# A change to a kernel

A Trainium2 kernel in raw Bass. Each change is traced through the code before it is run; then its result is given, and at the end why.

## The inputs

The reference program's inputs, by name, type and shape:

~~~text
x: float32 [8, 256, 128]
cond_256: float32 [8, 32]
L0_cond_rms_w: float32 [128]
L0_cond_wg_W: float32 [128, 8]
L0_cond_wg_b: float32 [8]
L0_cond_gg_W: float32 [32, 8]
L0_cond_gg_b: float32 [8]
L0_cond_W1: float32 [8, 128, 256]
L0_cond_b1: float32 [8, 256]
L0_cond_W2: float32 [8, 256, 256]
L0_cond_b2: float32 [8, 256]
L0_cond_W3: float32 [8, 256, 128]
L0_cond_b3: float32 [8, 128]
L1_cond_q_right: float32 [4, 32]
L1_cond_spectral_gate: float32 [1, 1, 1, 32]
~~~

## The kernel

This version passes the check below.

~~~python
from contextlib import ExitStack
import concourse.bass as bass
from concourse import mybir
F32 = mybir.dt.float32
F16 = mybir.dt.float16
I32 = mybir.dt.int32
ALU = mybir.AluOpType
ACT = mybir.ActivationFunctionType
X_AXIS = mybir.AxisListType.X
P = 128
BATCH, SEQ, H = 8, 256, 128
TOKENS = BATCH * SEQ
COLS = TOKENS // P
E, M, G = 8, 256, 32
TOP_K = 2
PAIRS = TOP_K * COLS
MC = M // P
UNROLL = 6
NOW = 3
NUM_TILES = (TOP_K * TOKENS + E * (P - 1)) // P
TABLE = NUM_TILES + 1
QUAT = 4
QD = H // QUAT
CHUNKS = 4
CPC = COLS // CHUNKS
LAST_PARTS = [(0, 4), (4, 8), (8, 12), (12, 14), (14, 16)]
ACT_SQUARES = 1
X_BANKS = [0, 1, 6, 7]
ROT_BANKS = [6, 7, 0, 1]
MASK = -3.0e38
HOT_PARTS = 8
DVE_PARTS = 5
PART = PAIRS // HOT_PARTS
GATHERS_AHEAD = 7
EPS_RMS = 1e-6
EPS_QUAT = 1e-8
LEFT_PIECES = [(0, 4, 4, 0, True, 1), (1, 1, 3, 1, True, -1), (5, 5, 3, 0, False, 1),
               (7, 2, 2, 2, True, 1), (14, 1, 1, 1, True, 1), (11, 2, 2, 1, True, -1), (6, 1, 1, 3, True, -1)]
RIGHT_PIECES = [(0, 4, 4, 0, True, 1), (1, 1, 3, 1, True, -1), (5, 5, 3, 0, False, 1),
                (7, 2, 2, 2, True, -1), (14, 1, 1, 1, True, -1), (11, 2, 2, 1, True, 1), (6, 1, 1, 3, True, 1)]
B1_AT = 0
W1_AT = B1_AT + MC
B2_AT = W1_AT + M
W2_AT = B2_AT + MC
EARLY_COLS = W2_AT + MC * M
W3_AT, B3_AT = 0, MC * H
LATE_COLS = B3_AT + H
EXPERT_COLS = EARLY_COLS + LATE_COLS
FIRST_STEADY = UNROLL - 2
LAST_STEP = NUM_TILES
STEADY_TRIPS = (NUM_TILES - 2 - FIRST_STEADY) // UNROLL
PEEL_AFTER = FIRST_STEADY + STEADY_TRIPS * UNROLL
ROWS = -(-NUM_TILES // UNROLL)
LOOP_WARM_UPS = 20
WARM_UPS = 16
def live(t):
    return not isinstance(t, int) or 0 <= t < NUM_TILES
def transposes_last(i):
    return isinstance(i, int) and i < 2
def wait_count(engine, semaphore, count):
    if isinstance(count, int) and count <= 0:
        return
    engine.wait_ge(semaphore, count)
def moe_rotation(nc, x, cond, rms_w, wg_w, wg_b, gg_w, gg_b, w1, b1, w2, b2, w3, b3,
                 q_right, gate, out):
    y_rows = nc.dram_tensor("y_rows", (TOP_K * TOKENS + TABLE * P, H), F32, kind="Internal").ap()
    with ExitStack() as ctx:
        def sb(name, shape, dt=F32):
            return ctx.enter_context(nc.sbuf_tensor(name, shape, dt))
        def ps(name, shape):
            return ctx.enter_context(nc.psum_tensor(name, shape, F32))
        def sem(name):
            return ctx.enter_context(nc.semaphore(name))
        x_sb = sb("x_sb", [P, COLS, H])
        w3_sb = sb("w3_sb", [P, E * MC, H])
        b12_sb = sb("b12_sb", [2 * E * MC, P])
        b3_sb = sb("b3_sb", [E, H])
        rms_sb = sb("rms_sb", [H, 1])
        wg_sb = sb("wg_sb", [H, E])
        gate_b_sb = sb("gate_b_sb", [1, 2, E])
        gg_sb = sb("gg_sb", [G, E])
        cond_t = sb("cond_t", [G, BATCH])
        qr_t = sb("qr_t", [QD, QUAT])
        gate_t = sb("gate_t", [QD, 1])
        ident = sb("ident", [P, P])
        before = sb("before", [P, P], F16)
        ones16 = sb("ones16", [P, P], F16)
        ones_row = sb("ones_row", [1, P])
        lane_i = sb("lane_i", [P, P], I32)
        lane16 = sb("lane16", [P, P], F16)
        rev_e_i = sb("rev_e_i", [P, E], I32)
        rev_e = sb("rev_e", [P, E])
        minus16 = sb("minus16", [P, P], F16)
        token1_i = sb("token1_i", [P, COLS], I32)
        token1 = sb("token1", [P, COLS])
        spare_i = sb("spare_i", [P, TABLE], I32)
        spare = sb("spare", [P, TABLE])
        tiles_i = sb("tiles_i", [1, ROWS * UNROLL], I32)
        tiles_f = sb("tiles_f", [1, ROWS * UNROLL])
        zeros_e = sb("zeros_e", [P, E])
        x_sq = sb("x_sq", [P, COLS, H])
        x_t = sb("x_t", [H, COLS, P])
        wg_rms = sb("wg_rms", [H, E])
        cond_rep = sb("cond_rep", [G, BATCH, COLS])
        var = sb("var", [P, COLS])
        rms = sb("rms", [P, COLS])
        rstd = sb("rstd", [P, COLS])
        logits = sb("logits", [P, COLS, E])
        best = sb("best", [P, TOP_K, COLS])
        rest = sb("rest", [P, COLS, E])
        scaled_bias = sb("scaled_bias", [P, COLS, E])
        off_best = sb("off_best", [P, COLS, E])
        best_off = sb("best_off", [P, TOP_K, COLS])
        shifted = sb("shifted", [P, COLS, E])
        shifted_best = sb("shifted_best", [P, TOP_K, COLS])
        exp_best = sb("exp_best", [P, TOP_K, COLS])
        expv = sb("expv", [P, COLS, E])
        row_sum = sb("row_sum", [P, COLS])
        weight = sb("weight", [P, TOP_K, COLS])
        key = sb("key", [P, COLS, E])
        key_max = sb("key_max", [P, COLS])
        chosen = sb("chosen", [P, TOP_K, COLS, E])
        picks = sb("picks", [P, E, COLS], F16)
        picks_before = sb("picks_before", [P, E * COLS + 1], F16)
        zeros16 = sb("zeros16", [P, E * COLS], F16)
        count_up = sb("count_up", [P, E], I32)
        tile_count = sb("tile_count", [P, E], I32)
        tile_bound = sb("tile_bound", [P, E + 1])
        position = sb("position", [P, E, COLS])
        pos_chosen = sb("pos_chosen", [P, TOP_K, COLS, E])
        slot_i = sb("slot_i", [P, PAIRS], I32)
        lane_of_i = sb("lane_of_i", [P, PAIRS], I32)
        tile_of_i = sb("tile_of_i", [P, PAIRS], I32)
        neg_lane = sb("neg_lane", [P, PAIRS])
        lane_off = sb("lane_off", [P, PAIRS - DVE_PARTS * PART, P], F16)
        lane_hot = sb("lane_hot", [P, PAIRS, P], F16)
        tile_is = sb("tile_is", [P, PAIRS, TABLE], F16)
        tile_hot = sb("tile_hot", [P, PAIRS, TABLE], F16)
        second = sb("second", [P, TABLE])
        filled = sb("filled", [P, TABLE])
        is_second = sb("is_second", [P, TABLE])
        is_unused = sb("is_unused", [P, TABLE])
        row_1 = sb("row_1", [P, TABLE])
        gather_f = sb("gather_f", [P, TABLE])
        gather_row = sb("gather_row", [P, TABLE], I32)
        scatter_row = sb("scatter_row", [P, TABLE], I32)
        ended = sb("ended", [1, ROWS * UNROLL, E])
        expert_f = sb("expert_f", [1, ROWS * UNROLL])
        tile_col = sb("tile_col", [1, ROWS * UNROLL], I32)
        warm = sb("warm", [P, 1])
        q_sq = sb("q_sq", [QD, BATCH + QUAT])
        q_norm = sb("q_norm", [QD, 2])
        q_root = sb("q_root", [QD, 2])
        q_inv = sb("q_inv", [QD, 2])
        gate_inv = sb("gate_inv", [QD, 1])
        left = sb("left", [QD, QUAT * QUAT])
        right_t = sb("right_t", [QD, QUAT * QUAT])
        lr_prod = sb("lr_prod", [QD, QUAT, QUAT, QUAT])
        lr_sum = sb("lr_sum", [QD, QUAT, QUAT])
        coef = sb("coef", [QD, QUAT, QUAT])
        rot0 = sb("rot0", [H, H])
        rot = sb("rot", [H, H])
        w3_t = sb("w3_t", [H, E * MC, P])
        b3_t = sb("b3_t", [H, E])
        b3_cols = sb("b3_cols", [H, E, P])
        experts = sb("experts", [P, E, EXPERT_COLS])
        early_now = sb("early_now", [P, NOW, EARLY_COLS])
        late_now = sb("late_now", [P, UNROLL, LATE_COLS])
        x_g = sb("x_g", [P, UNROLL, H])
        x_gt = sb("x_gt", [H, P])
        h1_t = sb("h1_t", [P, 2, MC, P])
        h2_t = sb("h2_t", [P, MC, P])
        y = sb("y", [P, UNROLL, H])
        y_back = sb("y_back", [P, TOP_K, COLS, H])
        weight_diag = sb("weight_diag", [P, COLS, P])
        out_sb = sb("out_sb", [P, COLS, H])
        bank = [ps(f"bank{n}", [P, 512]) for n in range(8)]
        s_x = [sem(f"x_loaded{g}") for g in range(CHUNKS)]
        s_router_in, s_quat_in = sem("router_weights_loaded"), sem("quaternions_loaded")
        s_bias_in, s_b3_in = sem("gate_biases_loaded"), sem("b3_loaded")
        s_w12, s_w3, s_b12 = sem("w1_w2_loaded"), sem("w3_loaded"), sem("b1_b2_loaded")
        s_b12tp, s_b12t = sem("b1_b2_transposed"), sem("b1_b2_placed")
        s_const = sem("constants_made")
        s_pool = sem("pool_steps")
        s_signed = sem("quaternion_signs_placed")
        s_sq = sem("x_squared")
        s_tr = sem("x_transposed")
        s_xt = sem("x_t_copied")
        s_wgr = sem("wg_rms_made")
        s_bias = sem("gate_bias_done")
        s_logit = sem("logits_done")
        s_var, s_rms, s_qn, s_qroot = sem("var_made"), sem("rms_made"), sem("q_norm_made"), sem("q_root_made")
        s_shift, s_exp, s_weight = sem("logits_shifted"), sem("exp_made"), sem("weights_made")
        s_pick = sem("picks_made")
        s_rank, s_count = sem("ranks_done"), sem("picks_counted")
        s_dve = sem("router_steps")
        s_slot, s_lane_hot, s_tile_is, s_tile_hot = (sem("slots_made"), sem("lanes_one_hot"), sem("tiles_compared"),
                                                     sem("tiles_one_hot"))
        s_neg_lane, s_lane_off, s_act_hot = sem("lanes_negated"), sem("lanes_subtracted"), sem("last_lanes_one_hot")
        s_inv = sem("slots_inverted")
        s_tables, s_row = sem("tables_made"), sem("tile_rows_made")
        s_rot = sem("rotation_made")
        s_w3tp, s_w3t = sem("w3_transposed"), sem("w3_t_copied")
        s_w3rp, s_w3r = sem("w3_rotated"), sem("w3_rot_copied")
        s_b3tp, s_b3t, s_b3rp, s_b3r = sem("b3_transposed"), sem("b3_spread"), sem("b3_rotated"), sem("b3_rows_copied")
        s_gather = [sem(f"gathered{n}") for n in range(UNROLL)]
        s_early, s_late = sem("early_weights_fetched"), sem("late_weights_fetched")
        s_t0, s_xgt = sem("tile_transposed"), sem("tile_t_copied")
        s_l1, s_h1t = sem("layer1_done"), sem("h1_ready")
        s_l2, s_h2t = sem("layer2_half_done"), sem("h2_half_ready")
        s_l3, s_y = sem("layer3_done"), sem("y_ready")
        s_scatter = [sem(f"scattered{n}") for n in range(UNROLL)]
        s_back = [[sem(f"y{k}_loaded{g}") for g in range(len(LAST_PARTS))] for k in range(TOP_K)]
        s_diag, s_first, s_out, s_store = (sem("weight_diagonals_made"), sem("first_choice_added"), sem("out_made"),
                                           sem("stored"))
        block = ctx.enter_context(nc.Block())
        x_rows = x.rearrange("b s h -> (b s) h")
        x_pc = x_rows.rearrange("(p c) h -> p c h", c=COLS)
        out_pc = out.rearrange("b s h -> (b s) h").rearrange("(p c) h -> p c h", c=COLS)
        def chunk(g):
            return slice(g * CPC, (g + 1) * CPC)
        def out_psum(g, c):
            at = (c - LAST_PARTS[g][0]) * H
            return bank[(7 + g) % 8][:, at:at + H]
        @block.sync
        def _(sp):
            def load_x(g):
                sp.dma_start(x_sb[:, chunk(g), :], x_pc[:, chunk(g), :]).then_inc(s_x[g], 16)
            for g in range(CHUNKS):
                load_x(g)
            sp.dma_start(cond_t[:, :], cond.rearrange("b g -> g b"),
                         allow_slow_non_contiguous=True).then_inc(s_quat_in, 16)
            sp.dma_start(qr_t[:, :], q_right.rearrange("q d -> d q"),
                         allow_slow_non_contiguous=True).then_inc(s_quat_in, 16)
            sp.dma_start(gate_t[:, :], gate.rearrange("a b c d -> d (a b c)")).then_inc(s_quat_in, 16)
            sp.dma_start(gg_sb[:, :], gg_w).then_inc(s_bias_in, 16)
            sp.dma_start(gate_b_sb[:, 0, :], wg_b.rearrange("(a e) -> a e", a=1)).then_inc(s_bias_in, 16)
            sp.dma_start(gate_b_sb[:, 1, :], gg_b.rearrange("(a e) -> a e", a=1)).then_inc(s_bias_in, 16)
            sp.dma_start(b3_sb[:, :], b3).then_inc(s_b3_in, 16)
            for layer, b in enumerate((b1, b2)):
                sp.dma_start(b12_sb[layer * E * MC:(layer + 1) * E * MC, :],
                             b.rearrange("e (c p) -> (e c) p", p=P)).then_inc(s_b12, 16)
            sp.dma_start(w3_sb[:, :, :], w3.rearrange("e (c p) h -> p (e c) h", p=P)).then_inc(s_w3, 16)
            sp.dma_start(experts[:, :, W1_AT:W1_AT + M], w1.rearrange("e h m -> h e m")).then_inc(s_w12, 16)
            for c in range(MC):
                at = W2_AT + c * M
                sp.dma_start(experts[:, :, at:at + M],
                             w2[:, c * P:(c + 1) * P, :].rearrange("e p m -> p e m")).then_inc(s_w12, 16)
            for n in range(UNROLL):
                sp.wait_ge(s_scatter[n], 16 * len(range(n, NUM_TILES, UNROLL)))
            y_pc = y_rows[0:TOP_K * TOKENS, :].rearrange("(k p c) h -> p k c h", k=TOP_K, c=COLS)
            for g, (a, b) in enumerate(LAST_PARTS):
                for k in range(TOP_K):
                    sp.dma_start(y_back[:, k, a:b, :], y_pc[:, k, a:b, :]).then_inc(s_back[k][g], 16)
            for g, (a, b) in enumerate(LAST_PARTS):
                sp.wait_ge(s_out, g + 1)
                sp.dma_start(out_pc[:, a:b, :], out_sb[:, a:b, :]).then_inc(s_store, 16)
            sp.wait_ge(s_store, 16 * len(LAST_PARTS))
        @block.gpsimd
        def _(pool):
            pool.memset(ident[:, :], 0.0).then_inc(s_pool, 1)
            pool.wait_ge(s_pool, 1)
            pool.affine_select(out=ident[:, :], in_=ident[:, :], compare_op=ALU.not_equal, fill=1.0,
                               base=0, pattern=[[-1, P]], channel_multiplier=1).then_inc(s_const, 1)
            pool.wait_ge(s_quat_in, 16 * 3)
            pool.tensor_copy(cond_rep[:, :, :], cond_t[:, :].unsqueeze(2).to_broadcast([G, BATCH, COLS]))
            pool.memset(ones_row[:, :], 1.0).then_inc(s_const, 1)
            for table, q, pieces in ((left, cond_t, LEFT_PIECES), (right_t, qr_t, RIGHT_PIECES)):
                for first, stride, count, component, moves, sign in pieces:
                    source = q[:, component:component + count] if moves else \
                        q[:, component:component + 1].to_broadcast([QD, count])
                    last = pool.tensor_scalar(table[:, first:first + stride * (count - 1) + 1:stride], source,
                                              float(sign), None, ALU.mult)
            last.then_inc(s_signed, 1)
            pool.iota(rev_e_i[:, :], pattern=[[-1, E]], base=E, channel_multiplier=0)
            pool.memset(before[:, :], 1.0).then_inc(s_pool, 1)
            pool.wait_ge(s_pool, 2)
            pool.tensor_copy(rev_e[:, :], rev_e_i[:, :]).then_inc(s_const, 1)
            pool.affine_select(out=before[:, :], in_=before[:, :], compare_op=ALU.is_ge, fill=0.0,
                               base=-1, pattern=[[1, P]], channel_multiplier=-1)
            pool.memset(ones16[:, :], 1.0)
            pool.memset(minus16[:, :], -1.0)
            pool.memset(zeros16[:, :], 0.0)
            pool.memset(zeros_e[:, :], 0.0)
            pool.memset(picks_before[:, 0:1], 0.0)
            pool.memset(tile_bound[:, 0:1], 0.0)
            pool.iota(lane_i[:, :], pattern=[[1, P]], base=0, channel_multiplier=0)
            pool.iota(token1_i[:, :], pattern=[[1, COLS]], base=1, channel_multiplier=COLS)
            pool.iota(tiles_i[:, :], pattern=[[1, ROWS * UNROLL]], base=0, channel_multiplier=0)
            pool.iota(spare_i[:, :], pattern=[[P, TABLE]], base=TOP_K * TOKENS + 1,
                      channel_multiplier=1).then_inc(s_pool, 1)
            pool.wait_ge(s_pool, 3)
            pool.tensor_copy(lane16[:, :], lane_i[:, :])
            pool.tensor_copy(token1[:, :], token1_i[:, :])
            pool.tensor_copy(tiles_f[:, :], tiles_i[:, :])
            pool.tensor_copy(spare[:, :], spare_i[:, :]).then_inc(s_const, 1)
            for k in range(TOP_K):
                pairs = slice(k * COLS, (k + 1) * COLS)
                pool.wait_ge(s_tile_is, k + 1)
                pool.tensor_tensor(tile_hot[:, pairs, :], tile_is[:, pairs, :],
                                   token1[:, :].unsqueeze(2).to_broadcast([P, COLS, TABLE]),
                                   ALU.mult).then_inc(s_tile_hot, 1)
            def gather(t):
                wait_count(pool, s_t0, t - UNROLL + 1)
                pool.indirect_dma_start(
                    out=x_g[:, t % UNROLL, :], out_offset=None, in_=x_rows,
                    in_offset=bass.IndirectOffsetOnAxis(ap=gather_row[:, t:t + 1], axis=0),
                ).then_inc(s_gather[t % UNROLL], 16)
            def scatter(t):
                pool.wait_ge(s_y, t + 1)
                pool.indirect_dma_start(
                    out=y_rows, out_offset=bass.IndirectOffsetOnAxis(ap=scatter_row[:, t:t + 1], axis=0),
                    in_=y[:, t % UNROLL, :], in_offset=None,
                ).then_inc(s_scatter[t % UNROLL], 16)
            pool.wait_ge(s_tables, 1)
            for t in range(NUM_TILES + GATHERS_AHEAD):
                if t < NUM_TILES:
                    gather(t)
                if t == 0:
                    pool.wait_ge(s_tables, 3)
                if t >= GATHERS_AHEAD:
                    scatter(t - GATHERS_AHEAD)
        @block.scalar
        def _(act):
            act.dma_start(wg_sb[:, :], wg_w).then_inc(s_router_in, 16)
            act.dma_start(rms_sb[:, :], rms_w.rearrange("(h a) -> h a", a=1)).then_inc(s_router_in, 16)
            act.wait_ge(s_const, 1)
            act.activation(warm[:, :], ident[:, 0:1], ACT.Sqrt)
            for g in range(CHUNKS):
                if g < ACT_SQUARES:
                    act.wait_ge(s_x[g], 16)
                    act.activation(x_sq[:, chunk(g), :], x_sb[:, chunk(g), :], ACT.Square).then_inc(s_sq, 1)
                act.wait_ge(s_tr, g + 1)
                act.activation(x_t[:, chunk(g), :], bank[X_BANKS[g]][:, :], ACT.Copy).then_inc(s_xt, 1)
            act.wait_ge(s_var, 1)
            act.activation(rms[:, :], var[:, :], ACT.Sqrt).then_inc(s_rms, 1)
            act.wait_ge(s_qn, 1)
            act.activation(q_root[:, :], q_norm[:, :], ACT.Sqrt).then_inc(s_qroot, 1)
            act.wait_ge(s_b12tp, 1)
            for layer, at in enumerate((B1_AT, B2_AT)):
                act.activation(experts[:, :, at:at + MC],
                               bank[0][:, layer * E * MC:(layer + 1) * E * MC].rearrange("p (e c) -> p e c", c=MC),
                               ACT.Copy).then_inc(s_b12t, 1)
            act.wait_ge(s_b3tp, 1)
            act.activation(b3_t[:, :], bank[1][:, 0:E], ACT.Copy).then_inc(s_b3t, 1)
            act.wait_ge(s_b3t, 1)
            act.activation(b3_cols[:, :, :], b3_t[:, :].unsqueeze(2).to_broadcast([H, E, P]),
                           ACT.Copy).then_inc(s_b3t, 1)
            for g in range(CHUNKS):
                act.wait_ge(s_w3tp, g + 1)
                act.activation(w3_t[:, chunk(g), :], bank[6 + g % 2][:, :], ACT.Copy).then_inc(s_w3t, 1)
            act.wait_ge(s_shift, 2)
            act.activation(expv[:, :, :], shifted[:, :, :], ACT.Exp)
            act.activation(exp_best[:, :, :], shifted_best[:, :, :], ACT.Exp).then_inc(s_exp, 1)
            for g in range(CHUNKS):
                act.wait_ge(s_w3rp, g + 1)
                at = EARLY_COLS + W3_AT
                act.activation(experts[:, g * E // CHUNKS:(g + 1) * E // CHUNKS, at:at + MC * H],
                               bank[ROT_BANKS[g]][:, :].rearrange("p (e n) -> p e n", n=MC * H),
                               ACT.Copy).then_inc(s_w3r, 1)
            act.wait_ge(s_neg_lane, 1)
            for n in range(DVE_PARTS, HOT_PARTS):
                for k in range(n * PART, (n + 1) * PART):
                    last = act.activation(lane_off[:, k - DVE_PARTS * PART, :], lane16[:, :], ACT.Abs,
                                          bias=neg_lane[:, k:k + 1])
                last.then_inc(s_lane_off, 1)
                act.wait_ge(s_lane_off, n - DVE_PARTS + 1)
                act.activation(lane_hot[:, n * PART:(n + 1) * PART, :],
                               lane_off[:, (n - DVE_PARTS) * PART:(n - DVE_PARTS + 1) * PART, :],
                               ACT.Relu, scale=-1.0, bias=1.0).then_inc(s_act_hot, 1)
            for g in range(2):
                act.wait_ge(s_b3rp, g + 1)
                at = EARLY_COLS + B3_AT
                act.activation(experts[:, 4 * g:4 * g + 4, at:at + H],
                               bank[ROT_BANKS[g]][:, :].rearrange("p (e h) -> p e h", h=H), ACT.Copy).then_inc(s_b3r, 1)
            def relu1(t, u):
                act.wait_ge(s_l1, t + 1)
                for c in range(MC):
                    last = act.activation(h1_t[:, u % 2, c, :], bank[1 + u % 2][:, c * P:(c + 1) * P], ACT.Relu,
                                          bias=early_now[:, u % NOW, B1_AT + c:B1_AT + c + 1])
                last.then_inc(s_h1t, 1)
            def copy_tile_t(t, u):
                act.wait_ge(s_t0, t + 1)
                act.activation(x_gt[:, :], bank[0][:, 0:P], ACT.Copy).then_inc(s_xgt, 1)
            def relu2(t, u):
                for c in range(MC):
                    act.wait_ge(s_l2, t * MC + (c + 1))
                    act.activation(h2_t[:, c, :], bank[3 + c][:, 0:P], ACT.Relu,
                                   bias=early_now[:, u % NOW, B2_AT + c:B2_AT + c + 1]).then_inc(s_h2t, 1)
            def step(i, u):
                if live(i + 1):
                    relu1(i + 1, u + 1)
                if live(i + 2) and not transposes_last(i):
                    copy_tile_t(i + 2, u + 2)
                if live(i):
                    relu2(i, u)
                if live(i + 2) and transposes_last(i):
                    copy_tile_t(i + 2, u + 2)
            for i in range(-2, FIRST_STEADY):
                step(i, i)
            with act.Fori(0, STEADY_TRIPS) as n:
                for u in range(FIRST_STEADY, FIRST_STEADY + UNROLL):
                    step(n * UNROLL + u, u)
            for i in range(PEEL_AFTER, LAST_STEP + 1):
                step(i, i)
        @block.vector
        def _(dve):
            steps = [0]
            def step(instruction, filler=None):
                steps[0] += 1
                instruction.then_inc(s_dve, 1)
                if filler is not None:
                    filler()
                dve.wait_ge(s_dve, steps[0])
            def over_e(ap):
                return ap.unsqueeze(2).to_broadcast([P, COLS, E])
            dve.wait_ge(s_router_in, 16 * 2)
            dve.tensor_scalar(wg_rms[:, :], wg_sb[:, :], rms_sb[:, :], None, ALU.mult).then_inc(s_wgr, 1)
            for g in range(CHUNKS):
                if g >= ACT_SQUARES:
                    dve.wait_ge(s_x[g], 16)
                    dve.tensor_tensor(x_sq[:, chunk(g), :], x_sb[:, chunk(g), :], x_sb[:, chunk(g), :],
                                      ALU.mult).then_inc(s_sq, 1)
                dve.wait_ge(s_sq, g + 1)
                last = dve.tensor_reduce(var[:, chunk(g)], x_sq[:, chunk(g), :], X_AXIS, ALU.add)
            step(last)
            dve.tensor_scalar(var[:, :], var[:, :], 1.0 / H, EPS_RMS, ALU.mult, ALU.add).then_inc(s_var, 1)
            dve.wait_ge(s_quat_in, 16 * 3)
            dve.tensor_tensor(q_sq[:, 0:BATCH], cond_t[:, :], cond_t[:, :], ALU.mult)
            step(dve.tensor_tensor(q_sq[:, BATCH:], qr_t[:, :], qr_t[:, :], ALU.mult))
            dve.tensor_reduce(q_norm[:, 0:1], q_sq[:, 0:BATCH], X_AXIS, ALU.add)
            step(dve.tensor_reduce(q_norm[:, 1:2], q_sq[:, BATCH:], X_AXIS, ALU.add))
            dve.tensor_scalar(q_norm[:, :], q_norm[:, :], EPS_QUAT, None, ALU.add).then_inc(s_qn, 1)
            dve.wait_ge(s_rms, 1)
            dve.wait_ge(s_bias, 1)
            step(dve.tensor_tensor(scaled_bias[:, :, :], bank[3][:, 0:E].unsqueeze(1).to_broadcast([P, COLS, E]),
                                   over_e(rms[:, :]), ALU.mult))
            dve.wait_ge(s_logit, 1)
            step(dve.tensor_tensor(logits[:, :, :], bank[2][:, 0:P].rearrange("p (c e) -> p c e", e=E),
                                   scaled_bias[:, :, :], ALU.add))
            dve.wait_ge(s_const, 3)
            rev = rev_e[:, :].unsqueeze(1).to_broadcast([P, COLS, E])
            def pick(k, source, fillers):
                step(dve.tensor_reduce(best[:, k, :], source[:, :, :], X_AXIS, ALU.max), fillers[0])
                step(dve.tensor_tensor(key[:, :, :], source[:, :, :], over_e(best[:, k, :]), ALU.is_equal), fillers[1])
                step(dve.tensor_tensor(key[:, :, :], key[:, :, :], rev, ALU.mult), fillers[2])
                step(dve.tensor_reduce(key_max[:, :], key[:, :, :], X_AXIS, ALU.max), fillers[3])
                step(dve.tensor_tensor(chosen[:, k, :, :], rev, over_e(key_max[:, :]), ALU.is_equal), fillers[4])
            def spread(j):
                return dve.tensor_tensor(rot0[QD * j:QD * (j + 1), :].rearrange("p (i d) -> p i d", i=QUAT),
                                         ident[0:QD, 0:QD].unsqueeze(1).to_broadcast([QD, QUAT, QD]),
                                         coef[:, j, :].unsqueeze(2).to_broadcast([QD, QUAT, QD]), ALU.mult)
            def quaternion_product():
                dve.wait_ge(s_signed, 1)
                dve.tensor_tensor(
                    lr_prod[:, :, :, :],
                    left[:, :].rearrange("d (i k) -> d i k", k=QUAT).unsqueeze(1).to_broadcast([QD, QUAT, QUAT, QUAT]),
                    right_t[:, :].rearrange("d (j k) -> d j k", k=QUAT).unsqueeze(2).to_broadcast([QD, QUAT, QUAT, QUAT]),
                    ALU.mult)
            def invert_norms():
                dve.wait_ge(s_qroot, 1)
                dve.reciprocal(q_inv[:, :], q_root[:, :])
            pick(0, logits, [
                lambda: dve.reciprocal(rstd[:, :], rms[:, :]),
                lambda: dve.tensor_tensor(off_best[:, :, :], logits[:, :, :], over_e(best[:, 0, :]), ALU.subtract),
                lambda: (invert_norms(), quaternion_product()),
                lambda: dve.tensor_tensor(shifted[:, :, :], off_best[:, :, :], over_e(rstd[:, :]),
                                          ALU.mult).then_inc(s_shift, 1),
                lambda: (dve.tensor_reduce(lr_sum[:, :, :], lr_prod[:, :, :, :], X_AXIS, ALU.add),
                         dve.tensor_tensor(gate_inv[:, :], q_inv[:, 1:2], gate_t[:, :], ALU.mult))])
            step(dve.scalar_tensor_tensor(out=rest[:, :, :], in0=chosen[:, 0, :, :], scalar=MASK,
                                          in1=logits[:, :, :], op0=ALU.mult, op1=ALU.add))
            pick(1, rest, [
                lambda: dve.tensor_scalar(coef[:, :, :], lr_sum[:, :, :], q_inv[:, 0:1], gate_inv[:, :],
                                          ALU.mult, ALU.mult),
                lambda: dve.tensor_tensor(best_off[:, :, :], best[:, :, :],
                                          best[:, 0, :].unsqueeze(1).to_broadcast([P, TOP_K, COLS]), ALU.subtract),
                lambda: (spread(0), spread(1)),
                lambda: dve.tensor_tensor(shifted_best[:, :, :], best_off[:, :, :],
                                          rstd[:, :].unsqueeze(1).to_broadcast([P, TOP_K, COLS]),
                                          ALU.mult).then_inc(s_shift, 1),
                lambda: (spread(2), spread(3))])
            step(dve.tensor_tensor(picks[:, :, :].rearrange("p e c -> p c e"), chosen[:, 0, :, :],
                                   chosen[:, 1, :, :], ALU.add))
            dve.wait_ge(s_const, 4)
            dve.tensor_tensor_scan(picks_before[:, 1:], picks[:, :, :].rearrange("p e c -> p (e c)"),
                                   zeros16[:, :], 0.0, ALU.add, ALU.add).then_inc(s_pick, 1)
            dve.tensor_tensor(rot[:, :], rot0[:, :], ident[:, :], ALU.add).then_inc(s_rot, 1)
            dve.wait_ge(s_count, 1)
            step(dve.tensor_scalar(count_up[:, :], bank[4][:, 0:E], float(P - 1), None, ALU.add))
            step(dve.tensor_scalar(tile_count[:, :], count_up[:, :], P.bit_length() - 1, None, ALU.arith_shift_right))
            step(dve.tensor_tensor_scan(tile_bound[:, 1:], tile_count[:, :], zeros_e[:, :], 0.0, ALU.add, ALU.add))
            dve.wait_ge(s_rank, 1)
            step(dve.scalar_tensor_tensor(
                out=position[:, :, :], in0=tile_bound[:, 0:E].unsqueeze(2).to_broadcast([P, E, COLS]),
                scalar=float(P), in1=bank[5][:, 0:P].rearrange("p (e c) -> p e c", e=E),
                op0=ALU.mult, op1=ALU.add))
            step(dve.tensor_tensor(
                pos_chosen[:, :, :, :], chosen[:, :, :, :],
                position[:, :, :].rearrange("p e c -> p c e").unsqueeze(1).to_broadcast([P, TOP_K, COLS, E]), ALU.mult))
            step(dve.tensor_reduce(slot_i[:, :], pos_chosen[:, :, :, :].rearrange("p k c e -> p (k c) e"),
                                   X_AXIS, ALU.max))
            dve.tensor_scalar(tile_of_i[:, :], slot_i[:, :], 7, None, ALU.arith_shift_right).then_inc(s_slot, 1)
            dve.tensor_scalar(lane_of_i[:, :], slot_i[:, :], P - 1, None, ALU.bitwise_and).then_inc(s_slot, 1)
            dve.wait_ge(s_slot, 2)
            dve.tensor_scalar(neg_lane[:, :], lane_of_i[:, :], -1.0, None, ALU.mult).then_inc(s_neg_lane, 1)
            for k in range(TOP_K):
                pairs = slice(k * COLS, (k + 1) * COLS)
                dve.tensor_tensor(tile_is[:, pairs, :],
                                  lane16[:, 0:TABLE].unsqueeze(1).to_broadcast([P, COLS, TABLE]),
                                  tile_of_i[:, pairs].unsqueeze(2).to_broadcast([P, COLS, TABLE]),
                                  ALU.is_equal).then_inc(s_tile_is, 1)
            for n in range(DVE_PARTS):
                pairs = slice(n * PART, (n + 1) * PART)
                shape = [P, PART, P]
                dve.tensor_tensor(lane_hot[:, pairs, :], lane16[:, :].unsqueeze(1).to_broadcast(shape),
                                  lane_of_i[:, pairs].unsqueeze(2).to_broadcast(shape),
                                  ALU.is_equal).then_inc(s_lane_hot, 1)
            dve.wait_ge(s_inv, 1)
            step(dve.tensor_copy(second[:, :], bank[3][:, 0:TABLE]))
            step(dve.tensor_tensor(filled[:, :], bank[2][:, 0:TABLE], second[:, :], ALU.add))
            dve.tensor_scalar(gather_row[:, :], filled[:, :], -1.0, 0.0, ALU.add, ALU.max).then_inc(s_tables, 1)
            dve.tensor_scalar(is_second[:, :], second[:, :], 0.0, float(TOKENS), ALU.is_gt, ALU.mult)
            step(dve.scalar_tensor_tensor(out=is_unused[:, :], in0=filled[:, :], scalar=0.0, in1=spare[:, :],
                                          op0=ALU.is_equal, op1=ALU.mult))
            dve.tensor_tensor(row_1[:, :], filled[:, :], is_second[:, :], ALU.add).then_inc(s_tables, 1)
            dve.wait_ge(s_tables, 2)
            dve.scalar_tensor_tensor(out=scatter_row[:, :], in0=row_1[:, :], scalar=-1.0, in1=is_unused[:, :],
                                     op0=ALU.add, op1=ALU.add).then_inc(s_tables, 1)
            step(dve.tensor_tensor(ended[:, :, :], tiles_f[:, :].unsqueeze(2).to_broadcast([1, ROWS * UNROLL, E]),
                              tile_bound[0:1, 1:].unsqueeze(1).to_broadcast([1, ROWS * UNROLL, E]), ALU.is_ge))
            step(dve.tensor_reduce(expert_f[:, :], ended[:, :, :], X_AXIS, ALU.add))
            dve.tensor_scalar(tile_col[:, :], expert_f[:, :], float(E - 1), float(EXPERT_COLS),
                              ALU.min, ALU.mult).then_inc(s_row, 1)
            def fetch_early(t, u, expert_col):
                wait_count(dve, s_h2t, (t - (NOW - 1)) * MC)
                dve.tensor_copy(early_now[:, u % NOW, :],
                                experts_flat[:, bass.ds(expert_col, EARLY_COLS)]).then_inc(s_early, 1)
            def bias3(t, u, lap):
                dve.wait_ge(s_l3, t + 1)
                wait_count(dve, s_late, t + 1)
                wait_count(dve, s_scatter[u % UNROLL], 16 * lap)
                dve.tensor_tensor(y[:, u % UNROLL, :], bank[5 + u % 2][:, 0:H], late_now[:, u % UNROLL, B3_AT:B3_AT + H],
                                  ALU.add).then_inc(s_y, 1)
            def fetch_late(t, u, expert_col):
                if u == 0:
                    dve.wait_ge(s_w3r, CHUNKS)
                    dve.wait_ge(s_b3r, 2)
                wait_count(dve, s_y, t - (UNROLL - 1))
                dve.tensor_copy(late_now[:, u % UNROLL, :],
                                experts_flat[:, bass.ds(expert_col + EARLY_COLS, LATE_COLS)]).then_inc(s_late, 1)
            def step_tiles(i, u, lap, expert_col):
                if live(i + 2):
                    fetch_early(i + 2, u + 2, expert_col)
                if live(i - 1):
                    bias3(i - 1, u - 1, lap)
                if live(i + 2):
                    fetch_late(i + 2, u + 2, expert_col)
            dve.wait_ge(s_row, 1)
            dve.wait_ge(s_w12, 16 * 3)
            dve.wait_ge(s_b12t, 2)
            experts_flat = experts[:, :, :].rearrange("p e n -> p (e n)")
            now, ahead = [[dve.alloc_register(f"{name}{k}") for k in range(UNROLL)] for name in ("now", "ahead")]
            def column(register):
                return dve.snap(register, min_val=0, max_val=(E - 1) * EXPERT_COLS)
            dve.reg_load(now, tile_col[0:1, 0:UNROLL])
            dve.reg_load(ahead, tile_col[0:1, UNROLL:2 * UNROLL])
            for i in range(-2, FIRST_STEADY):
                step_tiles(i, i, (i - 1) // UNROLL, column(now[i + 2]))
            dve.wait_ge(s_exp, 1)
            step(dve.tensor_reduce(row_sum[:, :], expv[:, :, :], X_AXIS, ALU.add))
            step(dve.reciprocal(row_sum[:, :], row_sum[:, :]))
            dve.tensor_tensor(weight[:, :, :], exp_best[:, :, :],
                              row_sum[:, :].unsqueeze(1).to_broadcast([P, TOP_K, COLS]),
                              ALU.mult).then_inc(s_weight, 1)
            for k in range(UNROLL):
                dve.reg_mov(now[k], ahead[k])
            with dve.Fori(0, STEADY_TRIPS) as n:
                for k in range(UNROLL):
                    step_tiles(n * UNROLL + (FIRST_STEADY + k), FIRST_STEADY + k, n + (FIRST_STEADY + k - 1) // UNROLL,
                               column(now[k]))
                    if k == 1:
                        dve.reg_load(ahead, tile_col[0:1, bass.ds(n * UNROLL + 2 * UNROLL, UNROLL)])
                for k in range(UNROLL):
                    dve.reg_mov(now[k], ahead[k])
            for i in range(PEEL_AFTER, LAST_STEP + 1):
                step_tiles(i, i, (i - 1) // UNROLL, column(now[(i + 2) % UNROLL]))
            dve.wait_ge(s_weight, 1)
            for c in range(COLS):
                dve.tensor_scalar(weight_diag[:, c, :], ident[:, :], weight[:, 0, c:c + 1], None,
                                  ALU.mult).then_inc(s_diag, 1)
            for g, (a, b) in enumerate(LAST_PARTS):
                dve.wait_ge(s_back[1][g], 16)
                dve.wait_ge(s_first, g + 1)
                for c in range(a, b):
                    last = dve.scalar_tensor_tensor(out=out_sb[:, c, :], in0=y_back[:, 1, c, :],
                                                    scalar=weight[:, 1, c:c + 1], in1=out_psum(g, c),
                                                    op0=ALU.mult, op1=ALU.add)
                last.then_inc(s_out, 1)
        @block.tensor
        def _(pe):
            def transpose_x(g):
                pe.wait_ge(s_x[g], 16)
                for j in range(CPC):
                    last = pe.transpose(bank[X_BANKS[g]][:, j * P:(j + 1) * P], x_sb[:, g * CPC + j, :], ident[:, :])
                last.then_inc(s_tr, 1)
            def gate_logits(g):
                pe.wait_ge(s_xt, g + 1)
                for c in range(g * CPC, (g + 1) * CPC):
                    last = pe.matmul(bank[2][:, c * E:(c + 1) * E], x_t[:, c, :], wg_rms[:, :],
                                     start=True, stop=True)
                return last
            def keep_busy(count):
                for n in range(count):
                    pe.transpose(bank[7][:, 0:P], ident[:, :], ident[:, :])
            pe.wait_ge(s_const, 1)
            keep_busy(WARM_UPS)
            transpose_x(0)
            transpose_x(1)
            pe.wait_ge(s_wgr, 1)
            gate_logits(0)
            transpose_x(2)
            gate_logits(1)
            transpose_x(3)
            gate_logits(2)
            pe.wait_ge(s_bias_in, 16 * 3)
            pe.wait_ge(s_const, 2)
            pe.matmul(bank[3][:, 0:E], cond_rep[:, :, :].rearrange("g b c -> g (b c)"), gg_sb[:, :],
                      start=True, stop=False)
            pe.matmul(bank[3][:, 0:E], ones_row[:, :], gate_b_sb[:, 0, :], start=False, stop=False)
            pe.matmul(bank[3][:, 0:E], ones_row[:, :], gate_b_sb[:, 1, :], start=False, stop=True).then_inc(s_bias, 1)
            gate_logits(3).then_inc(s_logit, 1)
            pe.wait_ge(s_b3_in, 16)
            pe.transpose(bank[1][:, 0:E], b3_sb[:, :], ident[0:E, 0:E]).then_inc(s_b3tp, 1)
            pe.wait_ge(s_b12, 16 * 2)
            pe.transpose(bank[0][:, 0:2 * E * MC], b12_sb[:, :], ident[0:2 * E * MC, 0:2 * E * MC]).then_inc(s_b12tp, 1)
            pe.wait_ge(s_w3, 16)
            for g in range(CHUNKS):
                wait_count(pe, s_w3t, g - 1)
                for j in range(CPC):
                    last = pe.transpose(bank[6 + g % 2][:, j * P:(j + 1) * P], w3_sb[:, g * CPC + j, :], ident[:, :])
                last.then_inc(s_w3tp, 1)
            pe.wait_ge(s_const, 4)
            pe.wait_ge(s_pick, 1)
            at_start = picks_before[:, 0:E * COLS:COLS]
            pe.matmul(bank[4][:, 0:E], ones16[:, :], picks_before[:, COLS::COLS], start=True, stop=False)
            pe.matmul(bank[4][:, 0:E], minus16[:, :], at_start, start=False, stop=True).then_inc(s_count, 1)
            pe.matmul(bank[5][:, 0:P], before[:, :], picks[:, :, :].rearrange("p e c -> p (e c)"),
                      start=True, stop=False)
            pe.matmul(bank[5][:, 0:P], ones16[:, :], picks_before[:, 0:E * COLS], start=False, stop=False)
            pe.matmul(bank[5][:, 0:P].rearrange("p (e c) -> p e c", e=E), minus16[:, :],
                      at_start.unsqueeze(2).to_broadcast([P, E, COLS]), start=False, stop=True).then_inc(s_rank, 1)
            pe.wait_ge(s_rot, 1)
            pe.wait_ge(s_w3t, CHUNKS)
            pe.wait_ge(s_b12t, 2)
            for g in range(CHUNKS):
                for j in range(CPC):
                    last = pe.matmul(bank[ROT_BANKS[g]][:, j * P:(j + 1) * P], w3_t[:, g * CPC + j, :], rot[:, :],
                                     start=True, stop=True)
                last.then_inc(s_w3rp, 1)
            pe.wait_ge(s_b3t, 2)
            for g in range(2):
                pe.wait_ge(s_w3r, g + 1)
                for j in range(4):
                    last = pe.matmul(bank[ROT_BANKS[g]][:, j * H:(j + 1) * H], b3_cols[:, 4 * g + j, :], rot[:, :],
                                     start=True, stop=True)
                last.then_inc(s_b3rp, 1)
            for n in range(PAIRS):
                part, first = divmod(n, PART)
                if first == 0:
                    if part < DVE_PARTS:
                        pe.wait_ge(s_lane_hot, part + 1)
                    else:
                        pe.wait_ge(s_act_hot, part - DVE_PARTS + 1)
                if n % COLS == 0:
                    pe.wait_ge(s_tile_hot, n // COLS + 1)
                last = pe.matmul(bank[2 + n // COLS][:, 0:TABLE], lane_hot[:, n, :], tile_hot[:, n, :],
                                 start=n % COLS == 0, stop=n % COLS == COLS - 1)
            last.then_inc(s_inv, 1)
            pe.wait_ge(s_b3r, 2)
            keep_busy(LOOP_WARM_UPS)
            def transpose_tile(t, u, lap):
                pe.wait_ge(s_gather[u % UNROLL], 16 * (lap + 1))
                pe.transpose(bank[0][:, 0:P], x_g[:, u % UNROLL, :], ident[:, :]).then_inc(s_t0, 1)
            def layer1(t, u):
                pe.wait_ge(s_early, t + 1)
                pe.wait_ge(s_xgt, t + 1)
                for m in range(MC):
                    at = W1_AT + m * P
                    last = pe.matmul(bank[1 + u % 2][:, m * P:(m + 1) * P], early_now[:, u % NOW, at:at + P], x_gt[:, :],
                                     start=True, stop=True)
                last.then_inc(s_l1, 1)
            def layer2(t, u):
                pe.wait_ge(s_h1t, t + 1)
                for m in range(MC):
                    for c in range(MC):
                        at = W2_AT + c * M + m * P
                        last = pe.matmul(bank[3 + m][:, 0:P], early_now[:, u % NOW, at:at + P], h1_t[:, u % 2, c, :],
                                         start=c == 0, stop=c == MC - 1)
                    last.then_inc(s_l2, 1)
            def layer3(t, u):
                pe.wait_ge(s_late, t + 1)
                wait_count(pe, s_y, t - 1)
                for c in range(MC):
                    pe.wait_ge(s_h2t, t * MC + (c + 1))
                    at = W3_AT + c * H
                    last = pe.matmul(bank[5 + u % 2][:, 0:H], h2_t[:, c, :], late_now[:, u % UNROLL, at:at + H],
                                     start=c == 0, stop=c == MC - 1)
                last.then_inc(s_l3, 1)
            def step(i, u, lap):
                if live(i + 1):
                    layer1(i + 1, u + 1)
                if live(i - 1):
                    layer3(i - 1, u - 1)
                if live(i + 2) and not transposes_last(i):
                    transpose_tile(i + 2, u + 2, lap)
                if live(i):
                    layer2(i, u)
                if live(i + 2) and transposes_last(i):
                    transpose_tile(i + 2, u + 2, lap)
            for i in range(-2, FIRST_STEADY):
                step(i, i, (i + 2) // UNROLL)
            with pe.Fori(0, STEADY_TRIPS) as n:
                for u in range(FIRST_STEADY, FIRST_STEADY + UNROLL):
                    step(n * UNROLL + u, u, n + (u + 2) // UNROLL)
            for i in range(PEEL_AFTER, LAST_STEP + 1):
                step(i, i, (i + 2) // UNROLL)
            for g, (a, b) in enumerate(LAST_PARTS):
                for c in range(a, b):
                    pe.matmul(out_psum(g, c), x_t[:, c, :], rot[:, :], start=c == a, stop=False)
            for g, (a, b) in enumerate(LAST_PARTS):
                pe.wait_ge(s_back[0][g], 16)
                for c in range(a, b):
                    pe.wait_ge(s_diag, c + 1)
                    last = pe.matmul(out_psum(g, c), weight_diag[:, c, :], y_back[:, 0, c, :],
                                     start=False, stop=c == b - 1)
                last.then_inc(s_first, 1)
INPUTS = ["x", "cond_256", "L0_cond_rms_w", "L0_cond_wg_W", "L0_cond_wg_b", "L0_cond_gg_W", "L0_cond_gg_b",
          "L0_cond_W1", "L0_cond_b1", "L0_cond_W2", "L0_cond_b2", "L0_cond_W3", "L0_cond_b3",
          "L1_cond_q_right", "L1_cond_spectral_gate"]
def kernel(**inputs):
    import numpy as np
    import concourse.bacc as bacc
    from concourse.bass_utils import run_bass_kernel_spmd
    nc = bacc.Bacc("TRN2", target_bir_lowering=False, num_devices=1)
    arrays, args = {}, []
    for name in INPUTS:
        a = np.ascontiguousarray(inputs[name])
        arrays[f"in_{name}"] = a
        args.append(nc.dram_tensor(f"in_{name}", a.shape, mybir.dt.from_np(a.dtype), kind="ExternalInput").ap())
    out = nc.dram_tensor("out_rotated", (BATCH, SEQ, H), F32, kind="ExternalOutput").ap()
    moe_rotation(nc, *args, out)
    result = run_bass_kernel_spmd(nc, [arrays], core_ids=[0])
    return result.results[0]["out_rotated"]
~~~

## The check

Each version is built for the chip and then run in the instruction-level simulator with its race detector on. The run must end, and the outputs must be finite and agree with the reference within bounds. A version can fail by a data race, a semaphore race, a deadlock, NaN or inf, wrong values, a read of memory that it has not written, or a refusal by the build. The simulator fills memory that was never written with NaN and refuses most reads of bytes that still belong to an earlier tile.

## Change 1, to the kernel above

~~~diff
--- before.py
+++ after.py
@@ -29,7 +29,7 @@
 ROT_BANKS = [6, 7, 0, 1]
 MASK = -3.0e38
 HOT_PARTS = 8
-DVE_PARTS = 5
+DVE_PARTS = 6
 PART = PAIRS // HOT_PARTS
 GATHERS_AHEAD = 7
 EPS_RMS = 1e-6
@@ -51,7 +51,6 @@
 STEADY_TRIPS = (NUM_TILES - 2 - FIRST_STEADY) // UNROLL
 PEEL_AFTER = FIRST_STEADY + STEADY_TRIPS * UNROLL
 ROWS = -(-NUM_TILES // UNROLL)
-LOOP_WARM_UPS = 20
 WARM_UPS = 16
 def live(t):
     return not isinstance(t, int) or 0 <= t < NUM_TILES
@@ -352,12 +351,6 @@
             act.wait_ge(s_shift, 2)
             act.activation(expv[:, :, :], shifted[:, :, :], ACT.Exp)
             act.activation(exp_best[:, :, :], shifted_best[:, :, :], ACT.Exp).then_inc(s_exp, 1)
-            for g in range(CHUNKS):
-                act.wait_ge(s_w3rp, g + 1)
-                at = EARLY_COLS + W3_AT
-                act.activation(experts[:, g * E // CHUNKS:(g + 1) * E // CHUNKS, at:at + MC * H],
-                               bank[ROT_BANKS[g]][:, :].rearrange("p (e n) -> p e n", n=MC * H),
-                               ACT.Copy).then_inc(s_w3r, 1)
             act.wait_ge(s_neg_lane, 1)
             for n in range(DVE_PARTS, HOT_PARTS):
                 for k in range(n * PART, (n + 1) * PART):
@@ -368,6 +361,12 @@
                 act.activation(lane_hot[:, n * PART:(n + 1) * PART, :],
                                lane_off[:, (n - DVE_PARTS) * PART:(n - DVE_PARTS + 1) * PART, :],
                                ACT.Relu, scale=-1.0, bias=1.0).then_inc(s_act_hot, 1)
+            for g in range(CHUNKS):
+                act.wait_ge(s_w3rp, g + 1)
+                at = EARLY_COLS + W3_AT
+                act.activation(experts[:, g * E // CHUNKS:(g + 1) * E // CHUNKS, at:at + MC * H],
+                               bank[ROT_BANKS[g]][:, :].rearrange("p (e n) -> p e n", n=MC * H),
+                               ACT.Copy).then_inc(s_w3r, 1)
             for g in range(2):
                 act.wait_ge(s_b3rp, g + 1)
                 at = EARLY_COLS + B3_AT
@@ -658,13 +657,6 @@
                     last = pe.matmul(bank[ROT_BANKS[g]][:, j * P:(j + 1) * P], w3_t[:, g * CPC + j, :], rot[:, :],
                                      start=True, stop=True)
                 last.then_inc(s_w3rp, 1)
-            pe.wait_ge(s_b3t, 2)
-            for g in range(2):
-                pe.wait_ge(s_w3r, g + 1)
-                for j in range(4):
-                    last = pe.matmul(bank[ROT_BANKS[g]][:, j * H:(j + 1) * H], b3_cols[:, 4 * g + j, :], rot[:, :],
-                                     start=True, stop=True)
-                last.then_inc(s_b3rp, 1)
             for n in range(PAIRS):
                 part, first = divmod(n, PART)
                 if first == 0:
@@ -677,8 +669,13 @@
                 last = pe.matmul(bank[2 + n // COLS][:, 0:TABLE], lane_hot[:, n, :], tile_hot[:, n, :],
                                  start=n % COLS == 0, stop=n % COLS == COLS - 1)
             last.then_inc(s_inv, 1)
-            pe.wait_ge(s_b3r, 2)
-            keep_busy(LOOP_WARM_UPS)
+            pe.wait_ge(s_b3t, 2)
+            for g in range(2):
+                pe.wait_ge(s_w3r, g + 1)
+                for j in range(4):
+                    last = pe.matmul(bank[ROT_BANKS[g]][:, j * H:(j + 1) * H], b3_cols[:, 4 * g + j, :], rot[:, :],
+                                     start=True, stop=True)
+                last.then_inc(s_b3rp, 1)
             def transpose_tile(t, u, lap):
                 pe.wait_ge(s_gather[u % UNROLL], 16 * (lap + 1))
                 pe.transpose(bank[0][:, 0:P], x_g[:, u % UNROLL, :], ident[:, :]).then_inc(s_t0, 1)
~~~

### Trace

1. Hunks in order.
 - `DVE_PARTS` 5→6: alters `lane_off` (shape `PAIRS - DVE_PARTS * PART`), the split of `lane_hot`, and the counts of `s_lane_hot`, `s_lane_off` and `s_act_hot`.
 - `LOOP_WARM_UPS` is removed.
 - ACT: the four `s_w3r` copies (banks 6, 7, 0, 1 into `experts`) move from before to after the lane one-hots.
 - PE: the b3 rotation (banks 6, 7; `s_b3t`, `s_w3r`, `s_b3rp`) moves from before to after the inversion matmuls.
 - PE: `pe.wait_ge(s_b3r, 2)` and `keep_busy(LOOP_WARM_UPS)` (bank 7) are removed.

2. Does the new split cover `lane_hot`? PAIRS = 32 and PART = 4. DVE makes parts 0..5, columns 0..23, so `s_lane_hot` reaches 6. ACT makes n = 6, 7. `lane_off` has 32-24 = 8 columns; the indices k-24 run 0..7, and slices 0..3 and 4..7 are read. `s_lane_off` waits for 1, then 2. PE waits for `s_lane_hot` 1..6, then `s_act_hot` 1, 2. All counts are reached.

3. Can the reordering deadlock? PE issues the w3 rotation, then the inversion, which needs `s_act_hot` 2, then b3. ACT now needs `s_neg_lane` first. DVE gives that after `s_rank`, which PE raises before the rotation. ACT then waits for `s_w3rp` 1..4, already issued by PE ahead of the inversion. PE's `s_w3r` 1, 2 come from those copies, and ACT's `s_b3rp` from PE. DVE's `fetch_late` at u = 0 waits for `s_w3r` 4 and `s_b3r` 2, none of which depends on that DVE point. No cycle appears.

4. Do the rotation writes still find free banks? The wait `s_b3t` 2 now follows the write to bank 1 at g = 3. `b3_t` was read from bank 1 by ACT before the `w3_t` copies, and ACT is strict FIFO, so `pe.wait_ge(s_w3t, CHUNKS)` covers it. That wait also covers banks 6 and 7, and `s_b12t` 2 covers bank 0. In the moved block, b3 g = 0 overwrites bank 6 after `s_w3r` 1, and g = 1 overwrites bank 7 after `s_w3r` 2. Banks 2 and 3, used by the inversion, take no part in the rotation.

5. The removed `pe.wait_ge(s_b3r, 2)` is next. ACT raises `s_b3r` after all four `s_w3r` copies, so it also told PE that ACT had finished reading banks 0 and 1. The remaining PE waits in that block stop at `s_w3r` 2, which releases only banks 6 and 7. Who next writes bank 0? At i = -2, `live(-1)` and `live(-2)` are false and `transposes_last(-2)` is true, so PE goes straight to `transpose_tile(0, 0, 0)`: `pe.wait_ge(s_gather[u % UNROLL], 16 * (lap + 1))`, that is `s_gather[0]` at 16, then a write to `bank[0][:, 0:P]`.

6. Does the gather carry an order with ACT's g = 2 read of `bank[ROT_BANKS[2]]` = bank 0? Gather 0 has no `s_t0` wait, since its count is -5. It follows `pool.wait_ge(s_tables, 1)`, given by DVE after `s_inv` 1. PE raises `s_inv` after `s_act_hot` 2. On ACT, `s_act_hot` 2 comes before the w3r copies now, so this chain ends ahead of the read in question. In the version before, the copies preceded it. DVE's `s_w3r` 4 wait sits in `fetch_late(0)`, after `s_tables`, and the gather does not await it. Nothing orders the g = 2 copy before `transpose_tile(0)`. The PSUM page of the Trainium skill states that TensorE writing and ScalarE reading one bank and quadrant together is a collision, and that engines need a semaphore there.

7. Would timing hide it? The gather's DMA costs about 2 µs and follows DVE table steps, while ACT's four 512-column copies may finish in that time. Values may therefore come out right, yet the delay is not an order.

8. Are there further places? `layer1(0)` writes bank 1 after `s_xgt` 1. That increment is made by `copy_tile_t(0)` on ACT, behind all the copies, so bank 1 is safe. Later uses of banks 6 and 7, by layer 3 and `out_psum`, come after `s_xgt` as well. The dropped warm-ups only wrote bank 7, which nobody reads as their result.

9. Weighing: counts, shapes and progress hold. The one fault is the write of bank 0 by `transpose_tile(0)` against ACT's g = 2 copy out of bank 0, unordered on every schedule though possibly apart in time. The forecast is a data race report in PSUM; a pass would need the detector to judge by actual overlap alone.

Verdict before the run: it fails with a data race (chance of passing: 17 in 100).

### Result

The version failed with a data race.

~~~text
PsumBankConflict: PSUM bank conflict (core 0): PE WRITE(bank0) and the earlier Activation READ(bank0) both use PSUM bank 0, partitions 0-31, and nothing orders them: the earlier instruction is Activation instruction #33 and engine PE is only synchronized with Activation instructions through #32.
Prior Instruction I-508 : ACT Activation wait:S[w3_rotated]>=3 out=[dt.float32@experts_set+5396:[[9248, 128], [1156, 2], [1, 256]]] in=[dt.float32@bank0_set:[[512, 128], [1, 512]], 0, 1, 0] func=ActivationFunctionType.Copy  update:S[w3_rot_copied]++1
Current Instruction I-1417 :  PE Matmult wait:S[gathered0]>=16 out=[dt.float32@bank0_set:[[512, 128], [1, 128]]] in=[dt.float32@ident_set:[[128, 128], [1, 128]], dt.float32@x_g_set:[[768, 128], [1, 128]]] start_tensor_calc=True stop_tensor_calc=True is_transpose=True tile_size=(128, 128) tile_position=(0, 0)  update:S[tile_transposed]++1
~~~

## Trying a fix

Steps 5 and 6 found this: Activation instruction #33, I-508, is the g = 2 copy, and PE's `s_w3r` waits stop at 2, hence through #32. I-1417 is `transpose_tile(0)`. PE must see `s_w3r` reach `CHUNKS` before that write to bank 0.

~~~diff
--- before.py
+++ after.py
@@ -677,4 +677,5 @@
                                      start=True, stop=True)
                 last.then_inc(s_b3rp, 1)
+            pe.wait_ge(s_w3r, CHUNKS)
             def transpose_tile(t, u, lap):
                 pe.wait_ge(s_gather[u % UNROLL], 16 * (lap + 1))
~~~

The wait orders the g = 2 and g = 3 copies, out of banks 0 and 1, before any tile work on PE. It cannot deadlock: the copies need only `s_w3rp` 1 to 4 and the lane one-hots, all fed earlier. The b3 copies out of banks 6 and 7 stay behind no PE wait here, but layer 3 reaches bank 6 only after `s_h2t`, which ACT raises behind them. A second hidden conflict is the remaining, small risk. Chance of passing: 93 in 100.

The patched version passed the check.

The run confirms that this wait orders the pair; the patched version was not run on a chip. The patch cures the fault. Bank 0 needs only `s_w3r` 3, so `CHUNKS` also holds `transpose_tile(0)` behind the g = 3 copy, giving up that overlap; `layer1(0)` waits behind that copy anyway through `s_xgt`. Restoring `pe.wait_ge(s_b3r, 2)` in the same place would also mend it.

## Why change 1 failed

Rule, from the PSUM page: two engines must not use one bank and quadrant at once, and the guard has to be a semaphore.

Before the change bank 0 had two guards on PE: its own waits for `s_act_hot` in the inversion loop, which ACT raised after all four copies, and the wait for `s_b3r`. Change 1 moved the copies behind `s_act_hot` and deleted the wait for `s_b3r`.

On a chip nothing orders the pair either. An overlap would raise `PSUM_COLLISION` and could corrupt the rotated W3. Gather 0 must cross PE, DVE and a DMA of roughly 2 µs fixed cost, so the copy has likely ended by then; not run.

The trace in hindsight. The forecast was right. Steps 5 and 6 decided it. Recounted: 8 `lane_off` columns, gather wait -5, and `s_b3t` and `s_w3r` counts all hold.

Step 4's "now follows the write to bank 1" is true of the order but misleads if read as an effect of the change: that wait stood after the rotation loop before the change too. Its closing by `pe.wait_ge(s_w3t, CHUNKS)` is sound.

Step 7's timing is an estimate; the result settles that the checker reports missing order. Step 9's doubt about a detector judging by actual overlap is settled against that for this pair. Step 8's bank 1 finding holds by `s_xgt`, and the patched version showed no second fault.

To carry over. When PSUM evacuation copies move later on one engine, or a wait that covered them is deleted, list every bank those copies read. For each bank, find a wait or a chain of waits that still orders the last copy out of it before the next use of that bank and quadrant by another engine.
